# A change to a kernel

A Trainium2 kernel in raw Bass. Each change is traced through the code before it is run; then its result is given, and at the end why.

## The inputs

From the reference program:

~~~python
kernel_name = 'mk_decoder_postln_d1_seqx_r4_ecc4c3'
~~~

The reference program's inputs, by name, type and shape:

~~~text
x: float32 [32, 256, 256]
ctx_1024: float32 [32, 120, 256]
fside_1xSxS2_0: float32 [1, 256, 120]
L0_attn_Wq: float32 [256, 256]
L0_attn_Wk: float32 [16, 256]
L0_attn_Wv: float32 [16, 256]
L0_xattn_W1: float32 [256, 256]
L0_xattn_b1: float32 [256]
L0_xattn_W2: float32 [256, 256]
L0_xattn_b2: float32 [256]
L0_ffn_Wg: float32 [8, 256]
L0_ffn_W1: float32 [8, 1024, 256]
L0_ffn_b1: float32 [8, 1024]
L0_ffn_Wo: float32 [256, 512]
L0_ffn_bo: float32 [256]
~~~

## The kernel

This version passes the check below. Parts that the changes do not touch are left out, as marked.

~~~python
from contextlib import ExitStack
import numpy as np
import concourse.bass as bass
from concourse import mybir
F32 = mybir.dt.float32
BF16 = mybir.dt.bfloat16
F32R = mybir.dt.float32r
U32 = mybir.dt.uint32
ALU = mybir.AluOpType
ACT = mybir.ActivationFunctionType
AX = mybir.AxisListType
P = 128
EPS = 1e-5
# ... lines 14 to 17 left out
class Step:
    def __init__(self, j, r):
        self.j, self.r = j, r
    def back(self, k):
        return Step(self.j, self.r - k)
    @property
    def fixed(self):
        return isinstance(self.j, int)
    @property
    def n(self):
        return 4 * self.j + self.r
    @property
    def half(self):
        return 2 * self.j + self.r // 2
    @property
    def s2(self):
        return self.r % 2
    @property
    def s4(self):
        return self.r % 4
def attention(nc, ctx, io, dram):
    B, S, D = io["x"].shape
# ... lines 40 to 43 left out
    QC = S // P
    E = io["wg_t"].shape[1]
# ... lines 46 to 48 left out
    GROUP = 4 * SC
    NGROUP = B // 4
    STRIDE = dram["stride"]
    def sb(name, shape, dt=F32):
        return ctx.enter_context(nc.sbuf_tensor(name, shape, dt))
    def ps(name, shape, dt=F32):
        return ctx.enter_context(nc.psum_tensor(name, shape, dt))
    def sem(name):
        return ctx.enter_context(nc.semaphore(name))
    qstack = sb("qstack", [P, 4, NH, S], BF16)
    with (nc.sbuf_tensor("w1", [P, DC, D], F32) as w1, nc.sbuf_tensor("w2t", [P, DC, D], F32) as w2t,
          nc.sbuf_tensor("wc", [P, DC, D], F32) as wc, nc.sbuf_tensor("gram", [P, DC, D], F32) as gram,
          nc.sbuf_tensor("ctx_t", [P, DC, 2, GROUP], F32) as ctx_t):
# ... lines 62 to 69 left out
    ident = sb("ident", [P, P])
    ident_b = sb("ident_b", [P, P], BF16)
    neg_half = sb("neg_half", [P, QC])
    neg_one = sb("neg_one", [P, QC])
    eps_c = sb("eps_c", [P, QC])
# ... lines 75 to 111 left out
    csum = sb("csum", [P, 2, QC])
    crec = sb("crec", [P, 2, QC])
    cprob_t = sb("cprob_t", [SC, 2, S])
# ... lines 115 to 117 left out
    mv2 = sb("mv2", [P, 2, QC, 2])
    vare2 = sb("vare2", [P, 2, QC])
# ... lines 120 to 126 stand in the diff
    top = sb("top", [P, 2, QC, 8])
    topi = sb("topi", [P, 2, QC, 8], U32)
    topf = sb("topf", [P, 2, QC, 2])
    gneg = sb("gneg", [P, 2, QC])
    gexp = sb("gexp", [P, 2, QC, E])
# ... lines 132 to 136 left out
    before = sb("before", [P, P], BF16)
# ... lines 138 to 142 left out
    base = dram["base"]
# ... lines 144 to 163 left out
    sm = {n: sem(n) for n in names}
    def wait(eng, name, value):
        if isinstance(value, int) and value <= 0:
            return
        eng.wait_ge(sm[name], value)
    def done(b, per=1, k=None):
        k = per if k is None else k
        return per * b.n + k
    def active(b):
        return not b.fixed or 0 <= b.n < B
    def clamp(b):
        return Step(0, B - 1) if b.fixed and b.n >= B else b
    def pipeline(eng, step):
        for r in range(8):
            step(Step(0, r))
        with eng.Fori(2, B // 4) as j:
            for r in range(4):
                step(Step(j, r))
        for r in range(7):
            step(Step(B // 4, r))
# ... lines 184 to 191 left out
    block = ctx.enter_context(nc.Block())
    @block.sync
    def _(sp):
# ... lines 195 to 197 left out
        for k in range(KROWS // DK):
            sp.dma_start(wk[:, :, k * DK:(k + 1) * DK],
                         io["wk_t"].rearrange("(c p) o -> p c o", p=P)).then_inc(sm["projections_loaded"], 16)
# ... lines 201 to 210 left out
        def load_experts(t):
            H2 = dram["b1"].shape[1] // E
            if t.n == B + 1:
                sp.dma_start(dram["bo"][:, :], io["bo"].unsqueeze(0).to_broadcast([P, D])
                             ).then_inc(dram["biases_loaded"], 16)
                for e in range(E):
                    sp.dma_start(dram["b1"][:, e * H2:(e + 1) * H2], io["f1_b"][e].unsqueeze(0).to_broadcast([P, H2])
                                 ).then_inc(dram["biases_loaded"], 16)
            if t.n == B + 3:
                wait(sp, "pv_done", 4 * B)
                wait(sp, "exp_done", UNITS * B)
                for e in range(E):
                    sp.dma_start(dram["w1_raw"][:, :, e * H2:(e + 1) * H2],
                                 io["f1_t"][e].rearrange("(c p) h -> p c h", p=P)
                                 ).then_inc(dram["w1_loaded"][e], 16)
        def load_xt(b):
            if active(b):
                wait(sp, "kv_projected", done(b.back(2)))
                sp.dma_start(xt[:, b.s2], io["x_t"][bass.ds(b.n, 1)].rearrange("o (c p) s -> p (o c) s", p=P)
                             ).then_inc(sm[f"xt_loaded{b.s2}"], 16)
        def step(t):
# ... lines 232 to 242 stand in the diff
                wait(sp, "y1_ready", done(b.back(2)))
                sp.dma_start(xres[:, b.s2], io["x"][bass.ds(b.n, 1)].rearrange("o (c p) d -> p (o c) d", p=P)
                             ).then_inc(sm[f"xres_loaded{b.s2}"], 16)
            b = t.back(4)
            if active(b):
                wait(sp, "cross_out", done(b.back(2)))
                sp.dma_start(ctxv[:, b.s2], io["context"][bass.ds(b.n, 1)].rearrange("o k d -> (o k) d")
                             ).then_inc(sm[f"ctxv_loaded{b.s2}"], 16)
            b = t.back(2)
            if active(b):
                wait(sp, "m_copied", done(b))
                sp.dma_start(qstack[KROWS:KROWS + MROWS, b.s4], mrows[:, b.s2]).then_inc(sm[f"m_stacked{b.s2}"], 16)
            b = t
            if active(b):
                wait(sp, "q1_cast", done(b))
                wait(sp, "q_split", done(b, 2))
                sp.dma_start(dram["q"][b.s2].rearrange("t (c p) s -> p t c s", p=P), qpart[:, b.s2]
                             ).then_inc(sm["q_stored"], 16)
                wait(sp, "q_stored", done(b, 16))
                wait(sp, "scored", done(b.back(4), UNITS))
                for i, part in enumerate(QPART):
                    sp.dma_start(qstack[i * DK:(i + 1) * DK, b.s4],
                                 dram["q"][b.s2, part].rearrange("(h d) s -> d h s", d=DK)
                                 ).then_inc(sm[f"q_stacked{b.s2}"], 16)
            if t.fixed:
                load_experts(t)
        pipeline(sp, step)
        for s in range(2):
            sp.wait_ge(sm[f"x2_stored{s}"], 16 * (B // 2))
    @block.gpsimd
    def _(pool):
        pool.memset(ident[:, :], 0.0).then_inc(sm["pool_chain"], 1)
        pool.memset(neg_half[:, :], -0.5)
        pool.memset(neg_one[:, :], -1.0)
        pool.memset(eps_c[:, :], EPS)
        pool.memset(all_ones[:, :], 1.0)
        pool.memset(before[:, :], 1.0)
# ... lines 280 to 286 stand in the diff
        pool.iota(iota_e[:, :, :], pattern=[[0, QC], [1, E]], base=0, channel_multiplier=0,
                  allow_small_or_imprecise_dtypes=True)
# ... lines 289 to 291 left out
        pool.affine_select(out=ident[:, :], in_=ident[:, :], compare_op=ALU.not_equal, fill=1.0, base=0,
                           pattern=[[-1, P]], channel_multiplier=1).then_inc(sm["pool_chain"], 1)
        pool.wait_ge(sm["pool_chain"], 3)
        pool.affine_select(out=before[:, :], in_=before[:, :], compare_op=ALU.is_gt, fill=0.0, base=0,
                           pattern=[[1, P]], channel_multiplier=-1)
        pool.tensor_copy(ident_b[:, :], ident[:, :]).then_inc(sm["consts_made"], 1)
        def rstd(b, var, mv, vare, nmean, out, shift, ready):
            wait(pool, var, done(b))
            pool.tensor_tensor(vare[:, b.s2], mv[:, b.s2, :, 1], eps_c[:, :], ALU.add)
            pool.tensor_tensor(nmean[:, b.s2], mv[:, b.s2, :, 0], neg_one[:, :], ALU.mult).then_inc(sm[ready], 1)
            wait(pool, ready, 3 * b.n + 1)
            pool.tensor_tensor(out[:, b.s2], vare[:, b.s2], neg_half[:, :], ALU.pow).then_inc(sm[ready], 1)
            wait(pool, ready, 3 * b.n + 2)
            pool.tensor_tensor(shift[:, b.s2], nmean[:, b.s2], out[:, b.s2], ALU.mult).then_inc(sm[ready], 1)
        def step(t):
            b7, b6, b4 = t.back(7), t.back(6), t.back(4)
            if active(b6):
                rstd(b6, "var2_ready", mv2, vare2, nmean2, rstd2, shift2, "rstd2_ready")
            if active(t):
                wait(pool, "q_rest", done(t))
                wait(pool, "q_stored", done(t.back(2), 16))
                pool.tensor_tensor(qpart[:, t.s2, 1], qrest[:, t.s2], one_c[:, :].unsqueeze(2).to_broadcast([P, DC, S]),
                                   ALU.mult).then_inc(sm["q_split"], 1)
                wait(pool, "slots_ready", done(b7))
                wait(pool, "q_split", 2 * t.n + 1)
                pool.tensor_tensor(qpart[:, t.s2, 2], qrest[:, t.s2], qpart[:, t.s2, 1], ALU.subtract
                                   ).then_inc(sm["q_split"], 1)
            if active(b7):
                if not active(t):
                    wait(pool, "slots_ready", done(b7))
                for c in range(QC):
                    for k in range(2):
                        pool.indirect_dma_start(
                            out=dram["lists"], out_offset=bass.IndirectOffsetOnAxis(
                                ap=slots[:, b7.s2, 2 * c + k:2 * c + k + 1], axis=0),
                            in_=x2[:, b7.s2, c, :], in_offset=None).then_inc(sm[f"dispatched{b7.s2}"], 16)
            if active(b4):
                wait(pool, "att_normed", done(b4, 2))
                wait(pool, f"xres_loaded{b4.s2}", 16 * b4.half + 16)
                pool.tensor_tensor(y1[:, b4.s2], att[:, b4.s2], xres[:, b4.s2], ALU.add).then_inc(sm["y1_ready"], 1)
                rstd(b4, "var1_ready", mv1, vare1, nmean1, rstd1, shift1, "rstd1_ready")
# ... lines 333 to 336 left out
    def _(pe):
# ... lines 338 to 409 left out
        def step(t):
            b1, b2, b3, b4, b5, b6 = (t.back(k) for k in range(1, 7))
# ... lines 412 to 530 left out
    def _(act):
        copy = nc.scalar.copy
# ... lines 533 to 560 left out
        def step(t):
            b2, b3, b4, b5, b6 = (t.back(k) for k in range(2, 7))
            for u in range(UNITS):
# ... lines 564 to 592 left out
                if u == 7 and active(b5):
# ... lines 594 to 596 left out
                    for c in range(QC):
                        last = nc.scalar.activation(cprob[:, b5.s2, c, :], cscore[:, b5.s2, c, :], ACT.Exp,
                                                    bias=cnegmax[:, b5.s2, c:c + 1],
# ... lines 600 to 605 left out
                if u == 11 and active(b6):
                    wait(act, "gate_max", done(b6))
                    wait(act, "comb_ready", done(b6.back(2)))
                    for c in range(QC):
                        nc.scalar.activation(gexp[:, b6.s2, c, :], logits[:, b6.s2, c, :], ACT.Exp,
                                             bias=gneg[:, b6.s2, c:c + 1], accum_out=gsum[:, b6.s2, c:c + 1])
                        last = nc.scalar.activation(gtop[:, b6.s2, c, :], top[:, b6.s2, c, 0:2], ACT.Exp,
                                                    bias=gneg[:, b6.s2, c:c + 1])
# ... lines 614 to 638 left out
    def _(dve):
# ... lines 640 to 654 left out
        def stats(y, out, b, name):
# ... lines 656 to 689 left out
        def step(t):
            b1, b2, b4, b5, b6, b7 = (t.back(k) for k in (1, 2, 4, 5, 6, 7))
            gate = lambda k: dve.wait_ge(sm["gate_link"], done(b6, 7, k))
            for u in range(UNITS):
# ... lines 694 to 785 left out
                if u == 12 and active(b6):
                    wait(dve, "gate_exp", done(b6))
                    v.scalar_tensor_tensor(gden[:, b6.s2], gsum[:, b6.s2], GATE_EPS, gtop[:, b6.s2, :, 0], ALU.mult,
                                           ALU.add).then_inc(sm["gate_link"], 1)
# ... lines 790 to 799 left out
                if u == 13 and active(b5):
                    wait(dve, "cross_exp", done(b5))
                    v.reciprocal(crec[:, b5.s2], csum[:, b5.s2]).then_inc(sm["crec_ready"], 1)
# ... lines 803 to 805 left out
                if u == 14 and active(b5):
                    wait(dve, "crec_ready", done(b5))
                    wait(dve, "cross_out", done(b5))
                    for c in range(QC):
                        last = v.scalar_tensor_tensor(y2[:, b5.s2, c, :], psA[:, c * D:(c + 1) * D],
                                                      crec[:, b5.s2, c:c + 1], x1[:, b5.s2, c, :], ALU.mult, ALU.add)
                    last.then_inc(sm["y2_ready"], 1)
            if t.fixed and t.n == 0:
                copy_vectors()
            for g in context_group(t, UNITS):
                copy_keybias(g)
            if active(b6):
# ... lines 818 to 828 stand in the diff
                now, then = base[:, b6.s2, :], base[:, 1 - b6.s2, :]
                v.tensor_tensor(place[:, b6.s2], count[:, 0:QC, :], now.unsqueeze(1).to_broadcast([P, QC, E]), ALU.add)
                v.tensor_tensor(then, count[:, QC, :], now, ALU.add).then_inc(sm["slot_link"], 1)
# ... lines 832 to 852 stand in the diff
    wo_lo = sb("wo_lo", [P, HC, D], F32R)
    cnt = sb("cnt", [P, E])
# ... lines 855 to 859 left out
    number = sb("number", [P, TILES])
    past = sb("past", [P, TILES])
    rowf = sb("rowf", [P, TILES])
    expf = sb("expf", [P, TILES])
    row_tab = sb("row_tab", [P, TILES], I32)
    exp_tab = sb("exp_tab", [P, TILES], I32)
    pad_place = sb("pad_place", [P, E])
    pad_rows = sb("pad_rows", [P, E], U32)
    pad = sb("pad", [P, ROW])
    partition = sb("partition", [P, 1])
    with nc.sbuf_tensor("wo_raw", [P, HC, D], F32) as wo_raw:
# ... lines 871 to 897 stand in the diff
            return
# ... lines 899 to 914 stand in the diff
        eng.wait_ge(sm["w1_rounded"], e + 1)
# ... lines 916 to 933 stand in the diff
        pool.memset(pad[:, :], 0.0).then_inc(sm["consts_made2"], 1)
        pool.iota(partition[:, :], pattern=[[0, 1]], base=0, channel_multiplier=1, allow_small_or_imprecise_dtypes=True)
# ... lines 936 to 949 stand in the diff
                ap=pad_rows[:, e:e + 1], axis=0), in_=pad[:, :], in_offset=None).then_inc(sm["pads_written"], 16)
# ... lines 951 to 972 stand in the diff
        pe.wait_ge(sm["consts_made2"], 2)
        pe.wait_ge(sm["tables_ready"], 2)
# ... lines 975 to 977 left out
        def product(out, hi, lo, w_hi, w_lo, chunks, columns, lo_ready):
            for k in range(chunks):
                part = slice(k * P, (k + 1) * P)
                mm(out, hi[:, part], w_hi[:, k, columns], start=k == 0, stop=False)
                mm(out, hi[:, part], w_lo[:, k, columns], start=False, stop=False)
            lo_ready()
            for k in range(chunks):
                last = mm(out, lo[:, k * P:(k + 1) * P], w_hi[:, k, columns], start=False, stop=k == chunks - 1)
            return last
        def load_expert(i):
            return pe.value_load(exp_tab[0:1, bass.ds(i.n, 1)], min_val=0, max_val=E - 1)
        ahead = []
        def step(t):
# ... lines 991 to 1028 stand in the diff
        act.wait_ge(sm["wo_loaded"], 16)
        copy(wo_hi[:, :, :], wo_raw[:, :, :]).then_inc(sm["wo_rounded"], 1)
        for e in range(E):
# ... lines 1032 to 1053 stand in the diff
        links = 0
        def link(ins):
            nonlocal links
# ... lines 1057 to 1059 left out
        dve.wait_ge(sm["consts_made2"], 2)
        last = base[:, 0, :]
        link(v.tensor_scalar(pad_place[:, :], last, partition[:, :], None, ALU.add))
        v.tensor_copy(pad_rows[:, :], pad_place[:, :]).then_inc(sm["pad_rows_ready"], 1)
# ... lines 1064 to 1068 left out
        for e in range(1, E):
            link(v.tensor_tensor(upto[:, e:e + 1], upto[:, e - 1:e], ntile[:, e:e + 1], ALU.add))
        link(v.tensor_scalar(skip[:, :], ntile[:, :], -float(P), float(STRIDE), ALU.mult, ALU.add))
        link(v.tensor_scalar(rowf[:, :], number[:, :], float(P), None, ALU.mult))
        link(v.memset(expf[:, :], 0.0))
        for e in range(E):
            link(v.tensor_scalar(past[:, :], number[:, :], upto[:, e:e + 1], None, ALU.is_ge))
            link(v.scalar_tensor_tensor(rowf[:, :], past[:, :], skip[:, e:e + 1], rowf[:, :], ALU.mult, ALU.add))
            link(v.tensor_tensor(expf[:, :], expf[:, :], past[:, :], ALU.add))
        v.tensor_scalar(row_tab[:, :], rowf[:, :], float(E * STRIDE), None, ALU.min).then_inc(sm["tables_ready"], 1)
        v.tensor_scalar(exp_tab[:, :], expf[:, :], float(E - 1), None, ALU.min).then_inc(sm["tables_ready"], 1)
        dve.wait_ge(sm["tables_ready"], 2)
        dve.wait_ge(sm["wo_rounded"], 1)
        v.tensor_tensor(wo_lo[:, :, :], wo_raw[:, :, :], wo_hi[:, :, :].bitcast(F32), ALU.subtract
                        ).then_inc(sm["wo_split"], 1)
        for e in range(E):
            if e not in POOL_SPLITS:
                split_w1(v, dve, e, "w1_split")
        dve.wait_ge(sm["w1_split"], E - len(POOL_SPLITS))
# ... lines 1088 to 1224 stand in the diff
    H2 = io["f1_b"].shape[1]
    T = B * S
    stride = T + P
# ... lines 1228 to 1235 stand in the diff
            "biases_loaded": ctx.enter_context(nc.semaphore("biases_loaded")),
            "w1_loaded": [ctx.enter_context(nc.semaphore(f"w1_loaded{e}")) for e in range(E)],
            "stride": stride,
            "out": out,
# ... lines 1240 to 1246 stand in the diff
    from concourse import bacc
    from concourse.bass_utils import run_bass_kernel_spmd
    a = {k: np.asarray(v) for k, v in inputs.items()}
    D = a["x"].shape[2]
# ... lines 1251 to 1270 left out
    arrays, io = {}, {}
    for name, array in laid.items():
        array = np.ascontiguousarray(array)
        arrays[f"in_{name}"] = array
        io[name] = nc.dram_tensor(f"in_{name}", array.shape, mybir.dt.from_np(array.dtype), kind="ExternalInput").ap()
    out = nc.dram_tensor("out", a["x"].shape, F32, kind="ExternalOutput").ap()
    decoder_layer(nc, io, out)
    result = run_bass_kernel_spmd(nc, [arrays], core_ids=[0])
    return result.results[0]["out"]
~~~

## The check

Each version is built for the chip and then run in the instruction-level simulator with its race detector on. The run must end, and the outputs must be finite and agree with the reference within bounds. A version can fail by a data race, a semaphore race, a deadlock, NaN or inf, wrong values, a read of memory that it has not written, or a refusal by the build. The simulator fills memory that was never written with NaN and refuses most reads of bytes that still belong to an earlier tile.

## Change 1, to the kernel above

~~~diff
--- before.py
+++ after.py
@@ -120,7 +120,7 @@
     nmean2 = sb("nmean2", [P, 2, QC])
     rstd2 = sb("rstd2", [P, 2, QC])
     shift2 = sb("shift2", [P, 2, QC])
-    ROW = D + E + 1
+    ROW = D + E + 2
     x2 = sb("x2", [P, 2, QC, ROW])
     x2t = sb("x2t", [P, 2, DC, S])
     logits = sb("logits", [P, 2, QC, E])
@@ -232,11 +232,11 @@
             load_xt(t)
             if t.fixed and t.n == 0:
                 load_setup()
-            b = t.back(6)
+            b = t.back(7)
             if active(b):
-                wait(sp, "x2_ready", done(b))
-                rows = dram["sum"][0:B * S, :].rearrange("(b s) d -> b s d", s=S)[bass.ds(b.n, 1)]
-                sp.dma_start(rows.rearrange("o (c p) d -> p (o c) d", p=P), x2[:, b.s2, :, 0:D]
+                wait(sp, "comb_ready", done(b))
+                rows = dram["sum"].rearrange("(b s) d -> b s d", s=S)[bass.ds(b.n, 1)]
+                sp.dma_start(rows.rearrange("o (c p) d -> p (o c) d", p=P), x2[:, b.s2, :, 0:D + E]
                              ).then_inc(sm[f"x2_stored{b.s2}"], 16)
             b = t.back(3)
             if active(b):
@@ -280,7 +280,7 @@
         pool.iota(base[:, 0, :], pattern=[[STRIDE, E]], base=0, channel_multiplier=0,
                   allow_small_or_imprecise_dtypes=True)
         for s in range(2):
-            pool.iota(x2[:, s, :, D + E], pattern=[[P, QC]], base=s * S, channel_multiplier=1,
+            pool.iota(x2[:, s, :, D + E], pattern=[[2 * P, QC]], base=2 * s * S, channel_multiplier=2,
                       allow_small_or_imprecise_dtypes=True)
         pool.memset(one_c[:, :], 1.0)
         pool.memset(ones_row[:, :], 1.0)
@@ -818,11 +818,11 @@
                 gate(7)
                 wait(dve, "hot_ready", done(b6))
                 for c in range(QC):
-                    last = v.scalar_tensor_tensor(x2[:, b6.s2, c, D:D + E], gexp[:, b6.s2, c, :],
+                    v.scalar_tensor_tensor(x2[:, b6.s2, c, D:D + E], gexp[:, b6.s2, c, :],
                                                   gden[:, b6.s2, c:c + 1], hotsum[:, b6.s2, c, :], ALU.mult, ALU.mult)
-                last.then_inc(sm["comb_ready"], 1)
+                v.tensor_copy(x2[:, b6.s2, :, D + E + 1], topf[:, b6.s2, :, 0]).then_inc(sm["comb_ready"], 1)
                 if not b6.fixed or b6.n >= 2:
-                    v.tensor_scalar(x2[:, b6.s2, :, D + E], x2[:, b6.s2, :, D + E], float(2 * S), None, ALU.add)
+                    v.tensor_scalar(x2[:, b6.s2, :, D + E], x2[:, b6.s2, :, D + E], float(4 * S), None, ALU.add)
                 wait(dve, "counted", done(b6))
                 wait(dve, "slot_link", 3 * b6.n - 2)
                 count = psB[:, 0:3 * E].rearrange("p (c e) -> p c e", e=E)
@@ -832,21 +832,29 @@
         pipeline(dve, step)
 def experts(nc, ctx, io, dram):
     base = dram["base"]
-    T, D = dram["sum"].shape
-    T -= P
+    T = dram["sum"].shape[0]
+    D = io["x"].shape[2]
     E, _, H2 = io["f1_t"].shape
     H = H2 // 2
     DC, HC = D // P, H // P
-    ROW = D + E + 1
+    ROW = dram["lists"].shape[1]
+    ID, FIRST = D + E, D + E + 1
     STRIDE = dram["stride"]
     TILES = 2 * T // P + E
+    QC = 2
+    PAIRS = T // (QC * P)
     def sb(name, shape, dt=F32):
         return ctx.enter_context(nc.sbuf_tensor(name, shape, dt))
     def ps(name, shape, dt=F32):
         return ctx.enter_context(nc.psum_tensor(name, shape, dt))
     I32 = mybir.dt.int32
+    with (nc.sbuf_tensor("rows", [P, 4, QC, 2 * H], F32) as rows, nc.sbuf_tensor("row_sum", [P, 4, H], F32) as row_sum,
+          nc.sbuf_tensor("x2in", [P, 4, QC, D + E], F32) as x2in, nc.sbuf_tensor("y", [P, 4, QC, D], F32) as y):
+        pass
     w1_lo = sb("w1_lo", [P, DC, E * H2], F32R)
     ident = sb("ident2", [P, P])
+    with nc.sbuf_tensor("result", [P, 4, QC, D], F32) as result:
+        pass
     w1_hi = sb("w1_hi", [P, DC, E * H2], F32R)
     w1_raw, b1, bo = dram["w1_raw"], dram["b1"], dram["bo"]
     wo_hi = sb("wo_hi", [P, HC, D], F32R)
@@ -871,27 +879,40 @@
         pass
     xe = sb("xe", [P, 4, ROW])
     hb = sb("hb", [P, 2, H])
-    g = sb("g", [P, 2, H])
+    g = sb("g", [P, 4, H])
     sig = sb("sig", [P, 2, H])
-    yb = sb("yb", [P, 2, D])
-    y = sb("y", [P, 2, D])
     xet_hi = sb("xet_hi", [P, 2, DC * P], F32R)
     xet_lo = sb("xet_lo", [P, 2, DC * P], F32R)
     gt_hi = sb("gt_hi", [P, 2, HC * P], F32R)
     gt_lo = sb("gt_lo", [P, 2, HC * P], F32R)
-    weight = sb("weight", [P, 4, 1])
-    token = sb("token", [P, 4], U32)
-    psX = ps("psX", [P, 512])
-    psG = ps("psG", [P, 512])
+    away = sb("away", [P, 4])
+    slot = sb("slot", [P, 4], U32)
+    csum = sb("csum2", [P, 2, QC])
+    stats = sb("stats3", [P, 4, QC, 6])
+    mv = sb("mv3", [P, 4, QC, 2])
+    vare = sb("vare3", [P, 4, QC])
+    rstd = sb("rstd3", [P, 4, QC])
+    nmean = sb("nmean3", [P, 4, QC])
+    shift = sb("shift3", [P, 4, QC])
+    neg_one = sb("neg_one3", [P, QC])
+    eps_c = sb("eps3", [P, QC])
+    neg_half = sb("neg_half3", [P, QC])
+    psX = ps("psX", [P, 2, D])
     psHa = ps("psHa", [P, 2, 512])
     psHb = ps("psHb", [P, 2, 512])
-    psY = ps("psY", [P, 2, 512])
+    psG = ps("psG", [P, 2, 512])
+    psY = ps("psY", [P, 2, D])
     names = ["wo_loaded", "w1_split_pool", "consts_made2", "pads_written", "table_link", "tables_ready", "pad_rows_ready",
              "xe_loaded0", "xe_loaded1", "xe_loaded2", "xe_loaded3",
-             "x_transposed", "b_product", "a_product", "g_transposed", "y_product",
+             "x_transposed", "b_product", "a_product",
              "w1_rounded", "w1_split", "wo_rounded", "wo_split",
-             "xet_rounded", "xet_split", "sig_ready", "gt_rounded", "gt_split",
-             "hb_ready", "ha_ready", "g_ready", "yb_ready", "y_ready", "token_ready", "summed"]
+             "xet_rounded", "xet_split", "sig_ready", "away_ready",
+             "hb_ready", "ha_ready", "g_ready", "g_stored0", "g_stored1", "g_stored2", "g_stored3",
+             "rows_loaded0", "rows_loaded1", "rows_loaded2", "rows_loaded3",
+             "x2_loaded0", "x2_loaded1", "x2_loaded2", "x2_loaded3",
+             "rows_added", "g_transposed", "gt_rounded", "gt_split", "y_product", "csum_ready", "x2_biased", "y_ready",
+             "stats3_ready", "var3_ready", "rstd3_ready", "normed",
+             "result_stored0", "result_stored1", "result_stored2", "result_stored3"]
     sm = {n: ctx.enter_context(nc.semaphore(n)) for n in names}
     def wait(eng, name, value):
         if isinstance(value, int) and value <= 0:
@@ -899,16 +920,26 @@
         eng.wait_ge(sm[name], value)
     def done(i, per=1):
         return per * (i.n + 1)
-    def active(i):
-        return not i.fixed or 0 <= i.n < TILES
+    def ring(i):
+        return 16 * (i.j + i.r // 4)
+    def active(i, count=TILES):
+        return not i.fixed or 0 <= i.n < count
     def pipeline(eng, step):
         for r in range(8):
             step(Step(0, r))
         with eng.Fori(2, TILES // 4) as j:
             for r in range(4):
                 step(Step(j, r))
+        for r in range(3):
+            step(Step(TILES // 4, r))
+    def pair_pipeline(eng, step):
+        for r in range(8):
+            step(Step(0, r))
+        with eng.Fori(2, PAIRS // 4) as j:
+            for r in range(4):
+                step(Step(j, r))
         for r in range(4):
-            step(Step(TILES // 4, r))
+            step(Step(PAIRS // 4, r))
     POOL_SPLITS = (1, 4, 6)
     def split_w1(ops, eng, e, name):
         part = slice(e * H2, (e + 1) * H2)
@@ -916,18 +947,40 @@
         ops.tensor_tensor(w1_lo[:, :, part], w1_raw[:, :, part], w1_hi[:, :, part].bitcast(F32), ALU.subtract
                           ).then_inc(sm[name], 1)
     block = ctx.enter_context(nc.Block())
+    stored_rows = dram["g_rows"][0:2 * T, :].rearrange("(b p c k) h -> b p c (k h)", p=P, c=QC, k=2)
+    x2_rows = dram["sum"].rearrange("(b p c) d -> b p c d", p=P, c=QC)
+    out = dram["out"].rearrange("b s d -> (b s) d").rearrange("(b p c) d -> b p c d", p=P, c=QC)
     @block.sync
     def _(sp):
         sp.dma_start(wo_raw[:, :, :], io["wo_t"].rearrange("(c p) d -> p c d", p=P)).then_inc(sm["wo_loaded"], 16)
         sp.wait_ge(sm["wo_split"], 1)
         sp.wait_ge(sm["tables_ready"], 2)
-        sp.wait_ge(sm["pads_written"], 16 * (E + 2))
+        sp.wait_ge(sm["pads_written"], 16 * (E + 1))
         def step(t):
             if active(t):
-                wait(sp, "y_ready", done(t.back(4)))
+                wait(sp, "g_ready", done(t.back(4)))
                 row = sp.value_load(row_tab[0:1, bass.ds(t.n, 1)], min_val=0, max_val=E * STRIDE)
                 sp.dma_start(xe[:, t.s4], dram["lists"][bass.ds(row, P), :]).then_inc(sm[f"xe_loaded{t.s4}"], 16)
         pipeline(sp, step)
+        sp.wait_ge(sm["a_product"], TILES)
+        def load_x2(t):
+            wait(sp, "y_ready", done(t.back(4), QC))
+            sp.dma_start(x2in[:, t.s4], x2_rows[bass.ds(t.n, 1)].rearrange("o p c d -> (o p) c d")
+                         ).then_inc(sm[f"x2_loaded{t.s4}"], 16)
+        def load_rows(t):
+            wait(sp, "rows_added", done(t.back(4), QC))
+            sp.dma_start(rows[:, t.s4], stored_rows[bass.ds(t.n, 1)].rearrange("o p c h -> (o p) c h")
+                         ).then_inc(sm[f"rows_loaded{t.s4}"], 16)
+        for n in range(4):
+            load_x2(Step(0, n))
+        for s in range(4):
+            sp.wait_ge(sm[f"g_stored{s}"], 16 * (TILES // 4))
+        def pair_step(t):
+            if active(t, PAIRS):
+                load_rows(t)
+                if not t.fixed or t.n >= 4:
+                    load_x2(t)
+        pair_pipeline(sp, pair_step)
     @block.gpsimd
     def _(pool):
         pool.memset(ident[:, :], 0.0)
@@ -936,14 +989,16 @@
         pool.iota(listbase[:, :], pattern=[[STRIDE, E]], base=0, channel_multiplier=0,
                   allow_small_or_imprecise_dtypes=True)
         pool.iota(number[:, :], pattern=[[1, TILES]], base=0, channel_multiplier=0, allow_small_or_imprecise_dtypes=True)
+        pool.memset(eps_c[:, :], EPS)
+        pool.memset(neg_one[:, :], -1.0)
+        pool.memset(neg_half[:, :], -0.5)
         pool.wait_ge(sm["consts_made2"], 1)
         pool.affine_select(out=ident[:, :], in_=ident[:, :], compare_op=ALU.not_equal, fill=1.0, base=0,
                            pattern=[[-1, P]], channel_multiplier=1)
-        pool.iota(pad[:, ROW - 1:ROW], pattern=[[0, 1]], base=T, channel_multiplier=1,
+        pool.iota(pad[:, ID:ID + 1], pattern=[[0, 1]], base=2 * T, channel_multiplier=2,
                   allow_small_or_imprecise_dtypes=True).then_inc(sm["consts_made2"], 1)
         pool.wait_ge(sm["consts_made2"], 2)
         pool.dma_start(dram["lists"][E * STRIDE:E * STRIDE + P, :], pad[:, :]).then_inc(sm["pads_written"], 16)
-        pool.dma_start(dram["sum"][T:T + P, :], pad[:, 0:D]).then_inc(sm["pads_written"], 16)
         pool.wait_ge(sm["pad_rows_ready"], 1)
         for e in range(E):
             pool.indirect_dma_start(out=dram["lists"], out_offset=bass.IndirectOffsetOnAxis(
@@ -951,22 +1006,39 @@
         for e in POOL_SPLITS:
             split_w1(pool, pool, e, "w1_split_pool")
         def step(t):
-            i, o = t.back(2), t.back(3)
-            if active(i):
-                wait(pool, "y_ready", done(o))
-                wait(pool, "summed", 16 * o.n)
-                wait(pool, "yb_ready", done(i))
-                pool.tensor_tensor(y[:, i.s2], yb[:, i.s2], weight[:, i.s4].to_broadcast([P, D]), ALU.mult
-                                   ).then_inc(sm["y_ready"], 1)
+            o = t.back(2)
+            if active(t):
+                wait(pool, f"xe_loaded{t.s4}", ring(t) + 16)
+                wait(pool, "g_ready", done(o))
+                pool.tensor_tensor(away[:, t.s4:t.s4 + 1], xe[:, t.s4, FIRST:FIRST + 1],
+                                   expf[:, bass.ds(t.n, 1)], ALU.subtract).then_inc(sm["away_ready"], 1)
             if active(o):
-                if o.fixed and not active(i):
-                    wait(pool, "y_ready", done(o))
-                    wait(pool, "summed", 16 * o.n)
-                pool.indirect_dma_start(out=dram["sum"], out_offset=bass.IndirectOffsetOnAxis(
-                    ap=token[:, o.s4:o.s4 + 1], axis=0), in_=y[:, o.s2], in_offset=None, compute_op=ALU.add
-                    ).then_inc(sm["summed"], 16)
+                if not active(t):
+                    wait(pool, "g_ready", done(o))
+                pool.indirect_dma_start(out=dram["g_rows"], out_offset=bass.IndirectOffsetOnAxis(
+                    ap=slot[:, o.s4:o.s4 + 1], axis=0), in_=g[:, o.s4], in_offset=None
+                    ).then_inc(sm[f"g_stored{o.s4}"], 16)
         pipeline(pool, step)
-        pool.wait_ge(sm["summed"], 16 * TILES)
+        def pair_step(t):
+            if active(t, PAIRS):
+                wait(pool, f"rows_loaded{t.s4}", ring(t) + 16)
+                for c in range(QC):
+                    wait(pool, "g_transposed", QC * t.n + c - 3)
+                    pool.tensor_tensor(row_sum[:, t.s2 * QC + c], rows[:, t.s4, c, 0:H], rows[:, t.s4, c, H:2 * H], ALU.add
+                                       ).then_inc(sm["rows_added"], 1)
+            b = t.back(3)
+            if active(b, PAIRS):
+                wait(pool, "var3_ready", done(b))
+                wait(pool, "normed", done(b.back(4)))
+                pool.tensor_tensor(vare[:, b.s4], mv[:, b.s4, :, 1], eps_c[:, :], ALU.add)
+                pool.tensor_tensor(nmean[:, b.s4], mv[:, b.s4, :, 0], neg_one[:, :], ALU.mult
+                                   ).then_inc(sm["rstd3_ready"], 1)
+                wait(pool, "rstd3_ready", 3 * b.n + 1)
+                pool.tensor_tensor(rstd[:, b.s4], vare[:, b.s4], neg_half[:, :], ALU.pow).then_inc(sm["rstd3_ready"], 1)
+                wait(pool, "rstd3_ready", 3 * b.n + 2)
+                pool.tensor_tensor(shift[:, b.s4], nmean[:, b.s4], rstd[:, b.s4], ALU.mult
+                                   ).then_inc(sm["rstd3_ready"], 1)
+        pair_pipeline(pool, pair_step)
     @block.tensor
     def _(pe):
         mm = nc.tensor.matmul
@@ -991,38 +1063,44 @@
             i = t.back(1)
             if active(i):
                 e = ahead.pop() if ahead else load_expert(i)
-            i = t
-            if active(i):
-                wait(pe, f"xe_loaded{i.s4}", 16 * (i.j + i.r // 4) + 16)
-                wait(pe, "xet_split", done(i.back(1)))
+            if active(t):
+                wait(pe, f"xe_loaded{t.s4}", ring(t) + 16)
+                wait(pe, "xet_split", done(t.back(2)))
                 for k in range(DC):
-                    last = nc.tensor.transpose(psX[:, k * P:(k + 1) * P], xe[:, i.s4, k * P:(k + 1) * P], ident[:, :])
+                    last = nc.tensor.transpose(psX[:, t.s2, k * P:(k + 1) * P], xe[:, t.s4, k * P:(k + 1) * P],
+                                               ident[:, :])
                 last.then_inc(sm["x_transposed"], 1)
-            i = t.back(1)
             if active(i):
                 wait(pe, "xet_rounded", done(i))
                 wait(pe, "hb_ready", done(i.back(2)))
                 product(psHb[:, i.s2, :], xet_hi[:, i.s2], xet_lo[:, i.s2], w1_hi, w1_lo, DC, bass.ds(e * H2 + H, H),
                         lambda: wait(pe, "xet_split", done(i))).then_inc(sm["b_product"], 1)
-            o = t.back(2)
-            if active(o):
-                wait(pe, "g_ready", done(o))
-                wait(pe, "gt_split", done(o.back(1)))
-                for k in range(HC):
-                    last = nc.tensor.transpose(psG[:, k * P:(k + 1) * P], g[:, o.s2, k * P:(k + 1) * P], ident[:, :])
-                last.then_inc(sm["g_transposed"], 1)
-            if active(i):
                 wait(pe, "ha_ready", done(i.back(2)))
                 product(psHa[:, i.s2, :], xet_hi[:, i.s2], xet_lo[:, i.s2], w1_hi, w1_lo, DC, bass.ds(e * H2, H),
                         lambda: None).then_inc(sm["a_product"], 1)
             if active(i) and active(t) and t.r % 4 != 3:
                 ahead.append(load_expert(t))
-            if active(o):
-                wait(pe, "gt_rounded", done(o))
-                wait(pe, "yb_ready", done(o.back(2)))
-                product(psY[:, o.s2, 0:D], gt_hi[:, o.s2], gt_lo[:, o.s2], wo_hi, wo_lo, HC, slice(0, D),
-                        lambda: wait(pe, "gt_split", done(o))).then_inc(sm["y_product"], 1)
         pipeline(pe, step)
+        def combine(m, s, c):
+            wait(pe, "gt_rounded", m + 1)
+            wait(pe, "y_ready", m - 1)
+            product(psY[:, c, :], gt_hi[:, c], gt_lo[:, c], wo_hi, wo_lo, HC, slice(0, D),
+                    lambda: wait(pe, "gt_split", m + 1)).then_inc(sm["y_product"], 1)
+        def pair_step(t):
+            b = t.back(1)
+            for c in range(QC):
+                if active(t, PAIRS):
+                    wait(pe, "rows_added", QC * t.n + c + 1)
+                    wait(pe, "gt_split", QC * t.n + c - 1)
+                    for k in range(HC):
+                        last = nc.tensor.transpose(psG[:, c, k * P:(k + 1) * P],
+                                                   row_sum[:, t.s2 * QC + c, k * P:(k + 1) * P], ident[:, :])
+                    last.then_inc(sm["g_transposed"], 1)
+                if c == 0 and active(b, PAIRS):
+                    combine(QC * t.n - 1, b, 1)
+                if c == 1 and active(t, PAIRS):
+                    combine(QC * t.n, t, 0)
+        pair_pipeline(pe, pair_step)
     @block.scalar
     def _(act):
         copy = nc.scalar.copy
@@ -1032,22 +1110,36 @@
             act.wait_ge(dram["w1_loaded"][e], 16)
             copy(w1_hi[:, :, e * H2:(e + 1) * H2], w1_raw[:, :, e * H2:(e + 1) * H2]).then_inc(sm["w1_rounded"], 1)
         def step(t):
-            i = t
-            if active(i):
-                wait(act, "x_transposed", done(i))
-                wait(act, "a_product", done(i.back(2)))
-                copy(xet_hi[:, i.s2], psX[:, 0:D]).then_inc(sm["xet_rounded"], 1)
-            o = t.back(2)
-            if active(o):
-                wait(act, "g_transposed", done(o))
-                wait(act, "y_product", done(o.back(2)))
-                copy(gt_hi[:, o.s2], psG[:, :]).then_inc(sm["gt_rounded"], 1)
+            if active(t):
+                wait(act, "x_transposed", done(t))
+                wait(act, "a_product", done(t.back(2)))
+                copy(xet_hi[:, t.s2], psX[:, t.s2]).then_inc(sm["xet_rounded"], 1)
             i = t.back(1)
             if active(i):
                 wait(act, "hb_ready", done(i))
                 wait(act, "g_ready", done(i.back(2)))
                 nc.scalar.activation(sig[:, i.s2], hb[:, i.s2], ACT.Sigmoid).then_inc(sm["sig_ready"], 1)
         pipeline(act, step)
+        def pair_step(t):
+            for c in range(QC):
+                if active(t, PAIRS):
+                    wait(act, "g_transposed", QC * t.n + c + 1)
+                    wait(act, "y_product", QC * t.n + c - 1)
+                    copy(gt_hi[:, c], psG[:, c]).then_inc(sm["gt_rounded"], 1)
+            b = t.back(3)
+            if active(b, PAIRS):
+                wait(act, "rstd3_ready", 3 * b.n + 3)
+                wait(act, f"result_stored{b.s4}", ring(b))
+                for c in range(QC):
+                    last = nc.scalar.activation(result[:, b.s4, c, :], y[:, b.s4, c, :], ACT.Identity,
+                                                scale=rstd[:, b.s4, c:c + 1], bias=shift[:, b.s4, c:c + 1])
+                last.then_inc(sm["normed"], 1)
+                wait(act, "normed", done(b))
+                act.dma_start(out[bass.ds(b.n, 1)].rearrange("o p c d -> (o p) c d"), result[:, b.s4]
+                              ).then_inc(sm[f"result_stored{b.s4}"], 16)
+        pair_pipeline(act, pair_step)
+        for s in range(4):
+            act.wait_ge(sm[f"result_stored{s}"], 16 * (PAIRS // 4))
     @block.vector
     def _(dve):
         v = nc.vector
@@ -1088,137 +1180,68 @@
         dve.wait_ge(sm["wo_split"], 1)
         dve.wait_ge(dram["biases_loaded"], 16 * (1 + E))
         def step(t):
-            x, i, o = t, t.back(1), t.back(2)
+            x, i = t, t.back(1)
             if active(x):
                 wait(dve, "xet_rounded", done(x))
-                v.tensor_tensor(xet_lo[:, x.s2], psX[:, 0:D], xet_hi[:, x.s2].bitcast(F32), ALU.subtract
+                v.tensor_tensor(xet_lo[:, x.s2], psX[:, x.s2], xet_hi[:, x.s2].bitcast(F32), ALU.subtract
                                 ).then_inc(sm["xet_split"], 1)
             if active(i):
                 e = dve.value_load(exp_tab[0:1, bass.ds(i.n, 1)], min_val=0, max_val=E - 1)
-                wait(dve, f"xe_loaded{i.s4}", 16 * (i.j + i.r // 4) + 16)
-                wait(dve, "summed", 16 * (i.n - 3))
                 wait(dve, "b_product", done(i))
                 wait(dve, "sig_ready", done(i.back(2)))
                 v.tensor_tensor(hb[:, i.s2], psHb[:, i.s2, :], b1[:, bass.ds(e * H2 + H, H)], ALU.add
                                 ).then_inc(sm["hb_ready"], 1)
-                v.tensor_copy(token[:, i.s4:i.s4 + 1], xe[:, i.s4, ROW - 1:ROW])
-                v.tensor_copy(weight[:, i.s4], xe[:, i.s4, bass.ds(e + D, 1)]).then_inc(sm["token_ready"], 1)
-            if active(o):
-                wait(dve, "gt_rounded", done(o))
-                v.tensor_tensor(gt_lo[:, o.s2], psG[:, :], gt_hi[:, o.s2].bitcast(F32), ALU.subtract
-                                ).then_inc(sm["gt_split"], 1)
-            if active(i):
+                wait(dve, "away_ready", done(i))
+                wait(dve, f"g_stored{i.s4}", ring(i))
+                v.scalar_tensor_tensor(slot[:, i.s4:i.s4 + 1], away[:, i.s4:i.s4 + 1], 0.0, xe[:, i.s4, ID:ID + 1],
+                                       ALU.not_equal, ALU.add)
                 wait(dve, "a_product", done(i))
-                wait(dve, "g_transposed", done(i.back(2)))
-                v.tensor_tensor(g[:, i.s2], psHa[:, i.s2, :], b1[:, bass.ds(e * H2, H)], ALU.add
+                v.tensor_tensor(g[:, i.s4], psHa[:, i.s2, :], b1[:, bass.ds(e * H2, H)], ALU.add
                                 ).then_inc(sm["ha_ready"], 1)
                 wait(dve, "ha_ready", done(i))
                 wait(dve, "sig_ready", done(i))
-                v.tensor_tensor(g[:, i.s2], g[:, i.s2], sig[:, i.s2], ALU.mult).then_inc(sm["g_ready"], 1)
-            if active(o):
-                wait(dve, "y_product", done(o))
-                wait(dve, "y_ready", done(o.back(2)))
-                v.tensor_tensor(yb[:, o.s2], psY[:, o.s2, 0:D], bo[:, :], ALU.add).then_inc(sm["yb_ready"], 1)
+                v.scalar_tensor_tensor(g[:, i.s4], g[:, i.s4], xe[:, i.s4, bass.ds(e + D, 1)], sig[:, i.s2], ALU.mult,
+                                       ALU.mult).then_inc(sm["g_ready"], 1)
         pipeline(dve, step)
-def final_norm(nc, ctx, io, dram):
-    T, D = dram["sum"].shape
-    T -= P
-    QC = 4
-    B = T // (P * QC)
-    def sb(name, shape, dt=F32):
-        return ctx.enter_context(nc.sbuf_tensor(name, shape, dt))
-    total = sb("total", [P, 4, QC, D])
-    stats = sb("stats3", [P, 4, QC, 6])
-    mv = sb("mv3", [P, 4, QC, 2])
-    vare = sb("vare3", [P, 4, QC])
-    rstd = sb("rstd3", [P, 4, QC])
-    nmean = sb("nmean3", [P, 4, QC])
-    shift = sb("shift3", [P, 4, QC])
-    neg_one = sb("neg_one3", [P, QC])
-    eps_c = sb("eps3", [P, QC])
-    neg_half = sb("neg_half3", [P, QC])
-    result = sb("result", [P, 4, QC, D])
-    names = ["consts_made3", "stats3_ready", "var3_ready", "rstd3_ready", "normed"]
-    names += [f"total_loaded{s}" for s in range(4)] + [f"result_stored{s}" for s in range(4)]
-    sm = {n: ctx.enter_context(nc.semaphore(n)) for n in names}
-    def wait(eng, name, value):
-        if isinstance(value, int) and value <= 0:
-            return
-        eng.wait_ge(sm[name], value)
-    def active(b):
-        return not b.fixed or 0 <= b.n < B
-    def pipeline(eng, step):
-        for r in range(8):
-            step(Step(0, r))
-        with eng.Fori(2, B // 4) as j:
-            for r in range(4):
-                step(Step(j, r))
-        for r in range(3):
-            step(Step(B // 4, r))
-    block = ctx.enter_context(nc.Block())
-    rows = dram["sum"][0:T, :].rearrange("(b p c) d -> b p c d", p=P, c=QC)
-    out = dram["out"].rearrange("b s d -> (b s) d").rearrange("(b p c) d -> b p c d", p=P, c=QC)
-    @block.sync
-    def _(sp):
-        def step(t):
-            if active(t):
-                wait(sp, "normed", t.n - 3)
-                sp.dma_start(total[:, t.s4], rows[bass.ds(t.n, 1)].rearrange("o p c d -> (o p) c d")
-                             ).then_inc(sm[f"total_loaded{t.s4}"], 16)
-        pipeline(sp, step)
-    @block.scalar
-    def _(act):
-        def step(t):
-            b = t.back(3)
-            if active(b):
-                wait(act, "rstd3_ready", 3 * b.n + 3)
-                wait(act, f"result_stored{b.s4}", 16 * (b.j + b.r // 4))
+        def split_rows(t, c):
+            wait(dve, "gt_rounded", QC * t.n + c + 1)
+            v.tensor_tensor(gt_lo[:, c], psG[:, c], gt_hi[:, c].bitcast(F32), ALU.subtract
+                            ).then_inc(sm["gt_split"], 1)
+        def finish(b, c):
+            wait(dve, "y_product", QC * b.n + c + 1)
+            if c == 0:
+                wait(dve, "normed", done(b.back(4)))
+                wait(dve, "x2_biased", done(b))
+            v.tensor_tensor(y[:, b.s4, c, :], psY[:, c, :], x2in[:, b.s4, c, 0:D], ALU.add).then_inc(sm["y_ready"], 1)
+        def pair_step(t):
+            b, q = t.back(1), t.back(2)
+            if active(t, PAIRS):
+                wait(dve, f"x2_loaded{t.s4}", ring(t) + 16)
+                v.tensor_reduce(csum[:, t.s2], x2in[:, t.s4, :, D:D + E], AX.X, ALU.add).then_inc(sm["csum_ready"], 1)
+                split_rows(t, 0)
+            if active(b, PAIRS):
+                finish(b, 1)
+            if active(q, PAIRS):
+                wait(dve, "stats3_ready", done(q))
+            if active(t, PAIRS):
+                wait(dve, "csum_ready", done(t))
                 for c in range(QC):
-                    last = nc.scalar.activation(result[:, b.s4, c, :], total[:, b.s4, c, :], ACT.Identity,
-                                                scale=rstd[:, b.s4, c:c + 1], bias=shift[:, b.s4, c:c + 1])
-                last.then_inc(sm["normed"], 1)
-                wait(act, "normed", b.n + 1)
-                act.dma_start(out[bass.ds(b.n, 1)].rearrange("o p c d -> (o p) c d"), result[:, b.s4]
-                              ).then_inc(sm[f"result_stored{b.s4}"], 16)
-        pipeline(act, step)
-        for s in range(4):
-            act.wait_ge(sm[f"result_stored{s}"], 16 * (B // 4))
-    @block.gpsimd
-    def _(pool):
-        pool.memset(eps_c[:, :], EPS)
-        pool.memset(neg_one[:, :], -1.0)
-        pool.memset(neg_half[:, :], -0.5).then_inc(sm["consts_made3"], 1)
-        pool.wait_ge(sm["consts_made3"], 1)
-        def step(t):
-            b = t.back(2)
-            if active(b):
-                wait(pool, "var3_ready", b.n + 1)
-                pool.tensor_tensor(vare[:, b.s4], mv[:, b.s4, :, 1], eps_c[:, :], ALU.add)
-                pool.tensor_tensor(nmean[:, b.s4], mv[:, b.s4, :, 0], neg_one[:, :], ALU.mult
-                                   ).then_inc(sm["rstd3_ready"], 1)
-                wait(pool, "rstd3_ready", 3 * b.n + 1)
-                pool.tensor_tensor(rstd[:, b.s4], vare[:, b.s4], neg_half[:, :], ALU.pow).then_inc(sm["rstd3_ready"], 1)
-                wait(pool, "rstd3_ready", 3 * b.n + 2)
-                pool.tensor_tensor(shift[:, b.s4], nmean[:, b.s4], rstd[:, b.s4], ALU.mult
-                                   ).then_inc(sm["rstd3_ready"], 1)
-        pipeline(pool, step)
-    @block.vector
-    def _(dve):
-        v = nc.vector
-        def step(t):
-            b = t.back(1)
-            if active(b):
-                wait(dve, "stats3_ready", b.n + 1)
-            if active(t):
-                wait(dve, f"total_loaded{t.s4}", 16 * (t.j + t.r // 4) + 16)
+                    last = v.scalar_tensor_tensor(x2in[:, t.s4, c, 0:D], bo[:, :], csum[:, t.s2, c:c + 1],
+                                                  x2in[:, t.s4, c, 0:D], ALU.mult, ALU.add)
+                last.then_inc(sm["x2_biased"], 1)
+            if active(q, PAIRS):
                 for c in range(QC):
-                    last = v.bn_stats(stats[:, t.s4, c, :], total[:, t.s4, c, :])
+                    last = v.bn_aggr(mv[:, q.s4, c, :], stats[:, q.s4, c, :])
+                last.then_inc(sm["var3_ready"], 1)
+            if active(b, PAIRS):
+                wait(dve, "y_ready", QC * b.n + QC)
+                for c in range(QC):
+                    last = v.bn_stats(stats[:, b.s4, c, :], y[:, b.s4, c, :])
                 last.then_inc(sm["stats3_ready"], 1)
-            if active(b):
-                for c in range(QC):
-                    last = v.bn_aggr(mv[:, b.s4, c, :], stats[:, b.s4, c, :])
-                last.then_inc(sm["var3_ready"], 1)
-        pipeline(dve, step)
+            if active(t, PAIRS):
+                split_rows(t, 1)
+                finish(t, 0)
+        pair_pipeline(dve, pair_step)
 def decoder_layer(nc, io, out):
     B, S, D = io["x"].shape
     E = io["wg_t"].shape[1]
@@ -1228,8 +1251,9 @@
     with ExitStack() as ctx:
         dram = {
             "q": nc.dram_tensor("q_parts", (2, 3, D, S), BF16, kind="Internal").ap(),
-            "sum": nc.dram_tensor("sums", (T + P, D), F32, kind="Internal").ap(),
-            "lists": nc.dram_tensor("lists", (E * stride + P, D + E + 1), F32, kind="Internal").ap(),
+            "sum": nc.dram_tensor("sums", (T, D + E), F32, kind="Internal").ap(),
+            "g_rows": nc.dram_tensor("g_rows", (2 * (T + P), H2 // 2), F32, kind="Internal").ap(),
+            "lists": nc.dram_tensor("lists", (E * stride + P, D + E + 2), F32, kind="Internal").ap(),
             "base": ctx.enter_context(nc.sbuf_tensor("base", [P, 2, E], F32)),
             "b1": ctx.enter_context(nc.sbuf_tensor("f_b1", [P, E * H2], F32)),
             "bo": ctx.enter_context(nc.sbuf_tensor("f_bo", [P, D], F32)),
@@ -1240,7 +1264,7 @@
         }
         with nc.sbuf_tensor("w1_raw", [P, D // P, E * H2], F32) as w1_raw:
             dram["w1_raw"] = w1_raw
-        for phase in (attention, experts, final_norm):
+        for phase in (attention, experts):
             with ExitStack() as own:
                 phase(nc, own, io, dram)
 def kernel(**inputs):
~~~

### Trace

1. The diff, hunk by hunk.
 - Attention: ROW grows to D+E+2. The x2 store moves from t.back(6) to t.back(7), waits on `comb_ready` and stores D+E columns. The ids double. A `tensor_copy` of topf goes to column D+E+1 and carries `comb_ready`; the id increment becomes 4*S.
 - Experts setup: QC, PAIRS, ID, FIRST; address-holding `with ... pass` blocks for rows, row_sum, x2in, y and result, placed before w1_lo and w1_hi; g gets 4 slots; new psX, psG, psY shapes; new semaphores.
 - Expert loop: SP loads xe, Pool computes away and scatters g, PE does two products, DVE makes slot and g. A pair loop follows on all five engines.
 - final_norm is removed; DRAM gains g_rows.

2. x2 store. Does SP's store at back(7) race with the next x2 writes? x2 slot b.s2 is next written for batch b+2. The DVE id update for b comes after `comb_ready` and touches column D+E, while the store reads columns 0:D+E, exclusive of it. The DVE combine writes D:D+E at b6 and its increment now sits on a later DVE copy. Is the earlier `scalar_tensor_tensor` complete when the copy's increment fires? The Trainium skill's PSUM page says the VectorE queue is strict FIFO, and its engine-attached updates fire on completion; in-order completion on one engine covers it, as `last.then_inc` did for c=0.

3. Reuse of x2: the waiters for x2_stored and dispatched for b+2 are in left-out lines. Before, the store was issued at step b+6; now at b+7. The x2 write for b+2 occurs around step b+7 or b+8, waiting on `x2_stored`. Could this deadlock? SP at step b+7 runs load_xt(b+7) first, which waits `kv_projected` for b+5, then the store waits `comb_ready` of b, produced by DVE at step b+6. x2 of b+2 is not needed for DVE's step b+6 unless b+2's normalisation occurs in step b+6 or sooner. x2 of b is made by step b+6 at the latest (the old store at back(6)), plausibly step b+5 or b+6, so b+2's is at b+7 or b+8. Its store wait is then met by SP's step b+7. SP's step b+7 order: load_xt, store, then xres. No cycle shows in the printed lines. The tail: r runs to 6 at Step(B//4), so t.n reaches B+6, back(7) reaches B-1. Every batch is stored.

4. Column D+E+1. Who writes topf and what is it? `topf` is [P,2,QC,2], index of the top two experts as float. Its writer and readiness are in left-out lines; `gate(7)` and `hot_ready` precede. hotsum and hot use topf, so it is complete by `hot_ready`. The scatter writes x2[:, b7.s2, c, :], the full ROW, after `slots_ready`, which is after comb_ready on DVE. The id `tensor_scalar` follows comb and precedes slots. Closed.

5. Ids. The base iota is 2*s*S + 2P*c + 2p, so id = 2*(s*S + c*P + p). Each reuse adds 4*S, two batches × 2. Token n maps to 2n. Pads: 2T + 2p. Slot adds `away != 0`: 0 or 1. Max slot = 2T+2*127+1 = 2(T+P)-1, within g_rows of 2(T+P) rows. The pads have FIRST = 0 from the memset, and a pad may yield either parity, in range. Duplicate pad destinations across DMAs are never read.

6. Are the two g_rows entries of a token always both written? The first expert e equals topf index 0, giving away 0; the second gives 1. `topi` U32 copied to topf and expf agree exactly. expf clamp: exp_tab is min(E-1), while expf itself can reach E-1 at most? expf counts `number >= upto[e]` for all E, so E for tail tiles beyond total; those load pad rows only. Good. Expf is read by Pool: written by DVE before `tables_ready`. Does Pool wait on it? Pool waits `xe_loaded{t.s4}`, which SP issues after `tables_ready` 2. Ordered transitively.

7. Pool's `expf[:, bass.ds(t.n, 1)]` is a plain SBUF read with register offset; `xe[..., FIRST:FIRST+1]` is valid. DVE `scalar_tensor_tensor(slot, away, 0.0, xe ID, not_equal, add)` gives (away != 0)+id, output U32 from fp32: ids below 2^24. slot's `tensor` waits: `g_stored{i.s4}` ring(i) = 16*(i.n//4), all prior uses of this slot. For Step(j,r).back(1), r may be -1: ring uses r//4 = -1, j-1: correct. Tile 4: ring 16, tile 0's scatter done. Good.

8. away slot: Pool for tile t waits g_ready of t-2; DVE read away of t-4 before its g_ready. Fine. RAW on Pool away: `away_ready` waited by DVE. xe reuse: SP waits g_ready of t-4. PE reads precede a_product of t-4, which DVE waits before g_ready; Pool read precedes away_ready. Closed. Pad count: pads_written: one direct DMA + E indirect = E+1. Matches.

9. Pipeline count. Steps run to TILES//4*4+2, back(2) reaches TILES-1. Requires TILES divisible by 4, as before. Pool: scatter o at step t after g_ready(o). Slot written before g on the same engine DVE, increments g_ready covers. DVE at i=t-1: `away_ready` done(i), Pool issued at step i after g_ready(i-2). No cycle.

10. DVE's g: psHa add uses g slot s4, fused product in place; ha_ready wait orders it. PE overwrites psHa of i after `ha_ready` done(i-2): fine. sig slot reuse: act waits g_ready(i-2). hb reuse: DVE waits sig_ready(i-2). psX: 2 slots at D each; if D=256, both lie in one 2 KiB bank. PE transposes tile t into slot t.s2 while DVE/ACT may read slot (t-1).s2 of the same bank, because PE waits only `xet_split` done(t-2). Is D 256? HC uses H=512 as printed `psG [P,512]` with HC*P; psA[:, c*D:(c+1)*D], psY was [P,2,512] sliced 0:D, so D ≤ 512. lines give `bn_stats` over D and psY now [P, 2, D]. With D=512 each slot is one bank. The old psX was [P,512] with 0:D read and psY padded to 512 with 0:D, which suggests D<512, since 0:D is otherwise pointless.

11. PSUM bank sum: psX 2D, psHa 2 banks, psHb 2, psG 2, psY 2D. Eight banks total: 6 + 4D/512 ≤ 8 forces D ≤ 256. With D=512 there would be 10 banks and no space. So D=256: psX is one bank, psY is one bank. Sharing is deliberate. Does it conflict?

12. Does the checker's race detector flag bank sharing? In step t, PE transposes into psX slot t.s2 after `xet_split`(t-2). Concurrently ACT may be copying psX slot (t-1).s2: PE at step t first ran step t-1, whose transposes for t-1 finished, then products for i=t-2. Then step t's transpose for t waits xe_loaded and xet_split(t-2) only. Products of step t-1 concern t-2, and do not wait on xet_rounded(t-1). So ACT's `copy(xet_hi, psX[:, (t-1).s2])`, started after x_transposed(t-1), and DVE's subtract are unordered with PE's transpose into the same bank and quadrants. The Trainium skill's PSUM page says such a PE write against a reader at disjoint columns collides. ACT's copy waits `a_product(t-3)`, already past, so timing separates them by two products in normal runs, but nothing orders them.

13. The existing attention code: psA[:, c*D:(c+1)*D] with D=256 holds two c's in one bank, PE then one DVE read after both. Does the printed passing code ever share a bank between engines? psX, psG, psY were one slot per bank in experts, each with a strict wait such as `xet_split` done(i.back(1)). That padding to 512 kept banks apart.

14. psY likewise: [P,2,256] in one bank. PE `combine(m)` waits `y_ready` m-1, i.e. product m-2 consumed; DVE's finish for m-1 reads psY[:, other c] while PE writes product m. PE order: combine(m-1) increments y_product m; then transposes, then combine(m) waits gt_rounded m+1 and y_ready m-1. DVE order in pair_step: split_rows(t,0), finish(b,1), ..., split_rows(t,1), finish(t,0). For m=2t (c=0): the late part waits gt_split 2t+1, from split_rows(t,0), which precedes finish(b,1) (m-1). So PE writes product m in psY[:,0] while DVE reads psY[:,1]: not merely unordered, but directly adjacent in time. The PE `start=True` there clears bits for the whole bank, but the m-1 group is finished, so values are unharmed.

15. Pair-phase rest. csum = sum of gate weights; x2 + bo*csum + rows·wo matches the sum of weighted expert outputs. row_sum slots: Pool waits g_transposed 2n+c-3: 4 slots, right. rows reload waits rows_added of n-4. The aliased blocks rows/x2in/y lie over w1_lo; x2in loads wait `a_product` TILES, and rows overlay w1_lo too. result overlays w1_hi, written after PE is done. Space of the aliases fits w1_lo: rows 4*2*1024*4=32 KiB, row_sum 8, x2in about 8.3, y 8: 56.3 KiB against w1_lo 2*E*1024*4 = 64 KiB at E=8. gt_hi reuse waits y_product m-1: right. y reuse waits normed. Layouts of stored_rows (b p c) agree with x2_rows.

16. Weighing. Values, counts and lifetimes close. What stays open is the bank sharing in psX and psY: a PE write beside DVE or ACT reads of the same bank and quadrants with no order between them. The bank count in step 11 fixes D at 256 or less, so the sharing is real. The forecast is a data race through a PSUM bank, psX met first.

Verdict before the run: it fails with a data race (chance of passing: 30 in 100).

### Result

The version failed with a data race.

~~~text
PsumBankConflict: PSUM bank conflict (core 0): Activation READ(psX) and the earlier PE WRITE(psX) both use PSUM bank 0, partitions 0-31, and nothing orders them: the earlier instruction is PE instruction #3590 and engine Activation is only synchronized with PE instructions through #3588.
Prior Instruction I-7858 :  PE Matmult out=[dt.float32@psX_set+384:[[512, 128], [1, 128]]] in=[dt.float32@ident2_set:[[128, 128], [1, 128]], dt.float32@xe_set+394:[[1064, 128], [1, 128]]] start_tensor_calc=True stop_tensor_calc=True is_transpose=True tile_size=(128, 128) tile_position=(0, 0)  update:S[x_transposed]++1
Current Instruction I-9185 : ACT TensorCopy wait:S[x_transposed]>=1 out=[dt.float32r@xet_hi_set:[[512, 128], [1, 256]]] in=[dt.float32@psX_set:[[512, 128], [1, 256]]]  update:S[xet_rounded]++1
~~~

## Trying a fix

Step 12 found it: PE #3590 writes `psX_set+384`, tile 1's slot, while Activation, synchronized through #3588, reads tile 0's slot of bank 0. PE must wait for `xet_split` of the previous tile. Step 14's `psY` needs `y_ready` at `m`. No ninth bank is free for separation.

~~~diff
--- before.py
+++ after.py
@@ -1066,5 +1066,5 @@
             if active(t):
                 wait(pe, f"xe_loaded{t.s4}", ring(t) + 16)
-                wait(pe, "xet_split", done(t.back(2)))
+                wait(pe, "xet_split", done(t.back(1)))
                 for k in range(DC):
                     last = nc.tensor.transpose(psX[:, t.s2, k * P:(k + 1) * P], xe[:, t.s4, k * P:(k + 1) * P],
@@ -1084,5 +1084,5 @@
         def combine(m, s, c):
             wait(pe, "gt_rounded", m + 1)
-            wait(pe, "y_ready", m - 1)
+            wait(pe, "y_ready", m)
             product(psY[:, c, :], gt_hi[:, c], gt_lo[:, c], wo_hi, wo_lo, HC, slice(0, D),
                     lambda: wait(pe, "gt_split", m + 1)).then_inc(sm["y_product"], 1)
~~~

`xet_split` follows `xet_rounded`, so one wait covers both readers of `psX`; `y_ready` at `m` covers the DVE read of product m-1. Both producers stand earlier in DVE's order and need only products PE has already issued, so no cycle appears. Allocation is unchanged. The main risk is a fault hidden so far: scatters in flight together repeat pad rows of `g_rows`, which the race detector may report. Chance of passing: 73 in 100.

The patched version failed with a data race.

~~~text
RaceCondition: Single-core race (core 0)
WRITE(g_rows) without proper synchronization with prior op WRITE(g_rows) that updates g_stored3 to 528, but this WRITE only waited on g_stored3 >= 512. Both are SDMA packets (numbered per (queue, engine) ring, over the whole run, in the order their producers registered them): prior is packet #268 on SWDGE queue 0 (qPoolDynamic) engine 6; current is packet #269 on SWDGE queue 0 (qPoolDynamic) engine 0: different SDMA engines of one queue, and nothing but a waited semaphore orders packets across engines. Remedy: wait the earlier DMA's semaphore before issuing the later one, or keep every packet  [cut]
[cut]
~~~

### A second try, on top of the first

The bank conflict is gone and a fault that it hid now shows. The update of `g_stored3` to 528 is its 33rd scatter, so tile 131. The current write of `g_rows` waited only for 512, and its packet, #269, runs on engine 0 against #268 on engine 6. Pool gates a scatter on `g_ready`, and behind that DVE waits only for `ring(i)`, the scatter four tiles back. Pad rows share ids: every list's pads and the tail tiles hold `2 * T + 2 * p`, so scatters in flight can name the same row. These are likely tail tiles. The change set this off by replacing the `summed` wait with four ring semaphores. A repair must order each scatter after the one before. Waiting in Pool covers partial tiles too, which more tail rows would not.

~~~diff
--- before.py
+++ after.py
@@ -1016,4 +1016,6 @@
                 if not active(t):
                     wait(pool, "g_ready", done(o))
+                before_o = o.back(1)
+                wait(pool, f"g_stored{before_o.s4}", ring(before_o) + 16)
                 pool.indirect_dma_start(out=dram["g_rows"], out_offset=bass.IndirectOffsetOnAxis(
                     ap=slot[:, o.s4:o.s4 + 1], axis=0), in_=g[:, o.s4], in_offset=None
~~~

Each scatter now waits for the previous tile's full count, which chains all scatters. For tile 0 the count is 0 and the helper skips it; for tile 132 it is 528 on `g_stored3`. The awaited DMA was issued one step earlier on Pool, so no deadlock follows. The risk left is the pair loop, which the run had not yet reached: its overlays, counts and final values trace clean but are untested. Chance of passing: 80 in 100.

The patched version passed the check.

The run confirms the three waits together; none was tested alone, and the patched version was not run on a chip. The wait in Pool adds more order than needed, since scatters to disjoint rows wait too. The two waits on PE are what slots in one bank need, and they take back the looser order that the second `psX` slot was given. In try 1 "No ninth bank is free for separation" misleads: `psG` and `psY` idle in the tile loop, where `psX` is used, and `psHa` and `psHb` idle in the pair loop, where `psY` is. "need only products PE has already issued" is false: `finish` also waits for `normed`. Try 2's "must order each scatter" overstates: distinct rows would do; its tail tiles were a guess.

## Why change 1 failed

Two faults stood here. First, by the check's race detector and the Trainium skill's PSUM page, two engines on one bank and quadrant need an order even at disjoint columns. Before the change `psX` held one tile, and `wait(pe, "xet_split", done(i.back(1)))` kept PE back until both readers had finished. A chip would be harmed whenever the two overlap: that page reports `PSUM_COLLISION` and mostly wrong data for the reader.

Second, no order holds between DMA writes on different engines of one queue, and even in one ring a write is not ordered after an earlier write. Two DMA writes that name the same bytes need an order between them, here a waited semaphore. The old Pool code had one in `wait(pool, "summed", 16 * o.n)`. The message names no row, but by the ids in the printed code only pad rows repeat. They lie past `2 * T`, which `stored_rows` leaves out, so this second race would not change the output on a chip.

The trace in hindsight. Steps 10 to 12 decided the first fault: D at most 256 by the bank count, one bank, and a PE wait reaching back two tiles. Some side remarks are false.
Step 12: "timing separates them by two products in normal runs". Between tile 0's and tile 1's transposes there are none, since `t.back(1)` is inactive in step 0.
Step 13: "each with a strict wait". Old `psY` had two 512-wide slots and waited for `yb_ready` at `done(o.back(2))`.
Step 13 also: "one DVE read after both". The printed loop `for c in range(QC)` reads `psA` once for each `c`, after the one wait on `cross_out`.
Step 14's `psY` fault follows from the code, but no run reported it; the patched version orders it with `y_ready` at `m`.
Step 5 saw the repeated pad destinations and set them aside as "never read". That spares the values, but not the order of the writes, so step 16's "What stays open is the bank sharing" left out the fault that the second run showed.
Steps 3, 4 and 6 leaned on left-out lines.

To carry over. When a PSUM tensor gains a second slot and its writer's wait is loosened by one tile, compute the slot's bytes: slots narrower than 2 KiB can share a bank, and where they do, another engine's read of one slot must still be ordered with PE's write of the other in the same quadrant. When one semaphore for a chain of scatters becomes a ring, look for rows that two scatters in flight both name, padding included.
